# A change to a kernel

A Trainium2 kernel in raw Bass. Each change is traced through the code before it is run; then its result is given, and at the end why.

## The inputs

From the reference program:

~~~python
kernel_name = 'mk_sandwich_d1_jaxref_r8_6a6fe5'
~~~

The reference program's inputs, by name, type and shape:

~~~text
L0_attn_x: float32 [4, 512, 128]
L0_attn_w_qkv: float32 [384, 128]
L0_attn_w_out: float32 [128, 128]
L0_ffn_router_w: float32 [128, 8]
L0_ffn_w1: float32 [8, 128, 128]
L0_ffn_w2: float32 [8, 128, 128]
L0_ffn_shared_gate_up: float32 [128, 256]
L0_ffn_shared_down: float32 [128, 128]
L0_ffn_shared_gate_w: float32 [128, 1]
~~~

## The kernel

This version passes the check below. Parts that the changes do not touch are left out, as marked.

~~~python
import math
from contextlib import ExitStack
import concourse.bass as bass
from concourse import mybir
F32 = mybir.dt.float32
F32R = mybir.dt.float32r
U32 = mybir.dt.uint32
ACT = mybir.ActivationFunctionType
ALU = mybir.AluOpType
AX = mybir.AxisListType
P = 128
B, T, D = 4, 512, 128
NT = T // P
HT = NT // 2
TH = T // 2
# ... lines 16 to 18 left out
KEYS = 64
# ... lines 20 to 23 left out
E = 8
# ... lines 25 to 28 left out
ADDED = 4
# ... lines 30 to 34 left out
C_VM = C_ONE + G * HG
C_IO = C_VM + 2
C_END = C_IO + E
def hidden_bank(n):
    if n == E + 4:
# ... lines 40 to 50 stand in the diff
    return "yb" if scalar_k(b, k) else "ya", NT * mine.index((b, k)) + tiles
def made(b, k):
# ... lines 53 to 58 stand in the diff
            return ctx.enter_context(nc.sbuf_tensor(name, shape, dt))
        def sem(name):
            return ctx.enter_context(nc.semaphore(name))
        cst = sb("cst", [P, C_END])
        sel = sb("sel", [P, G, 8, 32], F32R)
        X = sb("X", [P, B, NT, D])
        XP = sb("XP", [P, B, NT, D])
        XN = sb("XN", [P, 2, NT, D])
# ... lines 67 to 89 left out
        XH = sb("XH", [P, B, T], F32R)
        XL = sb("XL", [P, B, T], F32R)
        w1n = sb("w1n", [P, E, D])
        w1h = sb("w1h", [P, E, D], F32R)
        w1l = sb("w1l", [P, E, D], F32R)
        w2n = sb("w2n", [P, E, D])
# ... lines 96 to 103 left out
        th = XN[:].rearrange("p n t d -> p n (t d)")
        hs = Pr[:].rearrange("p n j q -> p n (j q)")
        acc = X
        Tm = sb("Tm", [P, 3, NT, D])
        FO = XN
        LG = sb("LG", [P, B, NT, RC])
        DL = sb("DL", [P, B, NT, E + 1])
        EX = sb("EX", [P, B, NT, E + 1])
        EZ = sb("EZ", [P, B, NT])
# ... lines 113 to 116 left out
        CW = sb("CW", [P, B, NT, E])
        nmx = sb("nmx", [P, B, 3, NT])
        SG = sb("SG", [P, B, NT])
        mh = sb("mh", [P, B, NT])
        ST = sb("ST", [P, 4, B, NT, 6])
        MV = sb("MV", [P, 4, B, NT, 2])
        VE = sb("VE", [P, 4, B, NT])
        RS = sb("RS", [P, 4, B, NT])
        NM = sb("NM", [P, 4, B, NT])
# ... lines 126 to 128 left out
        ps = [ctx.enter_context(nc.psum_tensor(f"bank{i}", [P, 512], F32)) for i in range(8)]
        S1, S2 = ps[0:2], ps[2:4]
        PA, PBk = ps[4], ps[5]
        PC, PD = ps[6], ps[7]
        names = ("yz selz ld_cst ld_wqkv ld_wout ld_w1 ld_w2 ld_gu ld_dwn ld_rw "
                 "selr kones vzero vones mzero nhalf_set base_set "
# ... lines 135 to 141 stand in the diff
        ld_xp = [sem(f"ld_xp{b}") for b in range(B)]
        st, ag, ve, pw, nm = ([sem(f"{n}{k}") for k in range(4)] for n in ("st", "ag", "ve", "pw", "nm"))
        stored = [sem(f"stored{b}") for b in range(B)]
        ld_x0 = [sem(f"ld_x0_{h}") for h in range(2)]
# ... lines 146 to 152 left out
        def bank(t, n, w=P):
# ... lines 154 to 160 left out
        def wait_made(engine, b, k):
            name, value = made(b, k)
            engine.wait_ge(S[name], value)
        def wait_weighted(engine, m):
            name, value = weighted(m)
            engine.wait_ge(S[name], value)
        block = ctx.enter_context(nc.Block())
        @block.sync
        def _(sp):
            sp.dma_start(XP[:, 0, HT:NT], xp_v[0][:, HT:NT]).then_inc(ld_x0[1], 16)
            sp.dma_start(wqkv_n[:], w_qkvT.rearrange("d (c n) -> d c n", c=3)).then_inc(S["ld_wqkv"], 16)
            sp.dma_start(XP[:, 1], xp_v[1]).then_inc(ld_xp[1], 16)
            for b in range(2, B):
                sp.dma_start(XP[:, b], xp_v[b]).then_inc(ld_xp[b], 16)
# ... lines 175 to 212 left out
            for h in range(2):
                sp.wait_ge(S["fo"], HT * (h + 1))
                sp.dma_start(out_v[B - 1][:, HT * h:HT * (h + 1)],
                             FO[:, (B - 1) % 2, HT * h:HT * (h + 1)]).then_inc(stored[B - 1], 16)
# ... lines 217 to 219 left out
        def _(pool):
# ... lines 221 to 230 left out
            def w_low(lo, full, hi, hs_, n, signal):
                pool.wait_ge(hs_, n)
                nc.gpsimd.tensor_tensor(lo, full, hi.bitcast(F32), ALU.subtract).then_inc(signal, 1)
# ... lines 234 to 241 left out
            def router_exp(b):
                pool.wait_ge(S["base_set"], 2)
                pool.wait_ge(S["dl"], 2 * (b + 1))
# ... lines 245 to 251 stand in the diff
                pool.wait_ge(ld_x[b], 16)
                nc.gpsimd.tensor_tensor(TR[:, b], TR[:, b], X[:, b], ALU.add).then_inc(S["tr"], NT)
            def powers_0(h):
                t0, t1 = HT * h, HT * (h + 1)
# ... lines 256 to 259 left out
                nc.gpsimd.tensor_tensor(RS[:, 0, 0, t0:t1], VE[:, 0, 0, t0:t1], nhalf[:, t0:t1],
                                        ALU.pow).then_inc(pw[0], 1)
            def powers(k, b):
                pool.wait_ge(ve[k], b + 2 if k == 0 else b + 1)
                nc.gpsimd.tensor_tensor(RS[:, k, b], VE[:, k, b], nhalf[:], ALU.pow).then_inc(pw[k], 1)
            def router_low():
                w_low(rwl, rwn[:], rwh, S["rwhs"], 1, S["rwls"])
            def shared_low():
                w_low(gul[:], gun[:], guh[:], S["guhs"], 1, S["guls"])
# ... lines 269 to 279 stand in the diff
                nc.gpsimd.tensor_tensor(RS[:, 3, B - 1, t0:t1], VE[:, 3, B - 1, t0:t1], nhalf[:, t0:t1],
                                        ALU.pow).then_inc(pw[3], 1)
# ... lines 282 to 289 left out
            for i in range(B):
# ... lines 291 to 299 left out
                if i == B - 1:
                    add_weighted(0)
# ... lines 302 to 304 left out
            for b in range(B - 1):
                powers(3, b)
                if b == 0:
                    powers(1, B - 1)
                    add_rows(B - 1)
# ... lines 310 to 317 stand in the diff
            mm, tp = nc.tensor.matmul, nc.tensor.transpose
            def warm_up(n, width, to=S1[0]):
                for _ in range(n):
                    mm(to[:, 0:width], Y[:, 0], Y[:].rearrange("p t d -> p (t d)")[:, 0:width], start=True, stop=True)
            def split3(out_, wh, wl, vh, vl):
                mm(out_, wh, vh, start=True, stop=False)
                mm(out_, wl, vh, start=False, stop=False)
                return mm(out_, wh, vl, start=False, stop=True)
            def x_T_0(h):
# ... lines 327 to 333 stand in the diff
                pe.wait_ge(S["xT"], h + 1)
                if h == 0:
                    pe.wait_ge(S["ld_wqkv"], 16)
                t0, t1 = TH * h, TH * (h + 1)
                mm((PD, S2[1])[h][:, 0:KH], wqkv_n[:, 1], xT[:, t0:t1:2], start=True, stop=True).then_inc(S["kc"], 1)
                mm((PC, S2[0])[h][:, 0:TH], wqkv_n[:, 0], xT[:, t0:t1], start=True, stop=True).then_inc(S["qc"], 1)
            def select_k_0(h):
# ... lines 341 to 344 left out
                for g in range(G):
                    o = (PA, PBk)[h][0:MROW, g * KH:(g + 1) * KH]
                    mm(o, sel[:, g, 4:7], kch[:, KH * h:KH * (h + 1)], start=True, stop=False)
                    i = mm(o, sel[:, g, 5:8], kcl[:, KH * h:KH * (h + 1)], start=False, stop=True)
                i.then_inc(S["ks_ps"], 1)
            def select_q_0(h, pair):
                pe.wait_ge(S["qh"], h + 1)
                pe.wait_ge(S["ql"], h + 1)
                for j in range(2):
                    o = ((PC, PD), S2)[h][pair][0:MROW, j * TH:(j + 1) * TH]
                    mm(o, sel[:, 2 * pair + j, 0:3], qch[:, TH * h:TH * (h + 1)], start=True, stop=False)
                    i = mm(o, sel[:, 2 * pair + j, 2:5], qcl[:, TH * h:TH * (h + 1)], start=False, stop=True)
                i.then_inc(S["qs_ps"], 1)
            def x_T(b):
                if b == 1:
                    pe.wait_ge(S["ks"], 1)
                else:
                    pe.wait_ge(S["kl"], b + 1)
# ... lines 363 to 369 stand in the diff
                pe.wait_ge(S["xT"], b + 2)
                pe.wait_ge(*((S["ks"], 2) if b == 1 else (S["vb"], 2 * b)))
                mm(PBk[:], wqkv_n[:, 0], xT[:], start=True, stop=True).then_inc(S["qc"], 1)
            def k_project(b):
                pe.wait_ge(S["xT"], b + 2)
                mm(PA[:, 0:KB], wqkv_n[:, 1], xT[:, 0:T:2], start=True, stop=True).then_inc(S["kc"], 1)
            def values(b):
                pe.wait_ge(*((S["ql"], b + 2) if b else (S["qs_a"], 2)))
                pe.wait_ge(S["xk"], b + 1)
                for s in range(NT):
                    i = mm((PBk if b else PD)[:, s * P:(s + 1) * P], xk[:, s], wqkv_n[:, 2], start=True, stop=True)
                i.then_inc(S["v_ps"], 1)
            def scores_q(b, s, halves=(0, 1)):
                for half in halves:
                    n = (b * NT + s) * 2 + half
                    if b == 0:
                        pe.wait_ge(S["qs_a"], 2 * (s // HT) + half + 1)
                        pe.wait_ge(S["kb_d"], HG * (s // HT + 1))
# ... lines 388 to 392 left out
                    for j in range(2):
                        g = 2 * half + j
                        i = mm(S1[n % 2][:, j * 256:(j + 1) * 256], Qs[0:MROW, b % 2, g, s * P:(s + 1) * P],
# ... lines 396 to 540 left out
            def hidden(n, wh, wl, b):
                if b == 0:
                    if n == 0:
                        pe.wait_ge(S["vb"], 2 * B)
                        pe.wait_ge(S["kl"], B + 1)
                        pe.wait_ge(S["yc"], B - 2)
                        pe.wait_ge(S["lg"], B - 3)
                    elif n == 3:
                        pe.wait_ge(S["hp"], 1)
                    elif n >= 2:
                        wait_made(pe, 0, max(n - 4, -1))
                elif n < E + 5:
                    if n == E + 2:
                        pe.wait_ge(S["ex"], 8 * B)
                    elif n == E + 3:
# ... lines 556 to 558 left out
                elif n == E + 7:
                    wait_weighted(pe, E)
                else:
                    c, m = divmod(n - 3, E + 2)
                    if m == 1:
                        pe.wait_ge(S["hp"], c + 1)
                    else:
                        wait_made(pe, c, max(m - 2, -1))
                split3(ps[hidden_bank(n)][:], wh, wl, XH[:, b], XL[:, b]).then_inc(S["h"], 1)
            def outputs(n, lhs, w):
                if n < E + 1:
                    if n == 0:
                        pe.wait_ge(S["ex"], 8 * (B - 1))
                    elif n == 1:
                        pe.wait_ge(S["yc"], B - 1)
                    else:
                        wait_weighted(pe, n - 2)
                elif n < E + 4:
# ... lines 577 to 589 stand in the diff
                    pe.wait_ge(S["guhs"], 1)
                    pe.wait_ge(S["guls"], 1)
                hidden((E + 2) * b, guh[:, 0], gul[:, 0], b)
            def up(b):
                hidden((E + 2) * b + 1, guh[:, 1], gul[:, 1], b)
            def expert_h(b, e):
# ... lines 596 to 598 left out
                hidden((E + 2) * b + 2 + e, w1h[:, e], w1l[:, e], b)
            def shared_o(b):
                pe.wait_ge(S["hp"], b + 1)
                if b == 0:
                    pe.wait_ge(S["ld_dwn"], 16)
                outputs((E + 1) * b, (hs0 if b == 0 else hs)[:, 3], dwn[:])
            def expert_o(b, e):
                wait_made(pe, b, e)
# ... lines 607 to 612 stand in the diff
            output_T(i - 1)
            moe_in(i - 2)
            scores_k(i, 0, (0,))
# ... lines 616 to 620 left out
            shared_o(0)
# ... lines 622 to 649 left out
            expert_h(0, 7)
            router(i - 1)
            expert_o(0, 6)
# ... lines 653 to 659 stand in the diff
                shared_o(b)
# ... lines 661 to 667 stand in the diff
                    if b == 1 and e == 6:
# ... lines 669 to 685 stand in the diff
            def k_high_0(h):
                act.wait_ge(S["kc"], h + 1)
                A(kch[:, KH * h:KH * (h + 1)], (PD, S2[1])[h][:, 0:KH], ACT.Copy).then_inc(S["kh"], 1)
            def q_high_0(h):
                act.wait_ge(S["qc"], h + 1)
                A(qch[:, TH * h:TH * (h + 1)], (PC, S2[0])[h][:, 0:TH], ACT.Copy, scale=QSCALE).then_inc(S["qh"], 1)
            def k_rows_0(h):
                act.wait_ge(S["ks_ps"], h + 1)
                A(Ks[0:MROW, :, KH * h:KH * (h + 1)], (PA, PBk)[h][0:MROW, :].rearrange("p (g n) -> p g n", g=G),
                  ACT.Copy).then_inc(S["ks"], 1)
            def q_rows_0(h, pair):
                act.wait_ge(S["qs_ps"], 2 * h + pair + 1)
                A(Qs[0:MROW, 0, 2 * pair:2 * pair + 2, TH * h:TH * (h + 1)],
# ... lines 699 to 705 stand in the diff
                for t in tiles:
                    A(XN[:, b % 2, t], XP[:, b, t], ACT.Identity, scale=RS[:, 0, b, t:t + 1],
                      bias=NM[:, 0, b, t:t + 1]).then_inc(S["xn"], 1)
            def x_copy(b):
# ... lines 710 to 712 left out
                A(xT[:], PA[:], ACT.Copy).then_inc(S["xT"], 1)
            def max_rows(b, groups=(0, 1)):
# ... lines 715 to 717 left out
                for g in groups:
                    A(Qs[MROW:P, b % 2, g], PC[MROW:P, 0:T], ACT.Copy).then_inc(S["mev_a"], 1)
            def q_high(b):
# ... lines 721 to 725 left out
                A(qch[:], PBk[:], ACT.Copy, scale=QSCALE).then_inc(S["qh"], 1)
            def k_high(b):
# ... lines 728 to 732 left out
                A(kch[:], PA[:, 0:KB], ACT.Copy).then_inc(S["kh"], 1)
            def o_copy(b):
# ... lines 735 to 737 left out
                A(oT[:], PD[:], ACT.Copy).then_inc(S["oTs"], 1)
# ... lines 739 to 743 left out
            def v_blocks(b):
# ... lines 745 to 751 left out
                for j in range(2):
                    A(o[:, :, j * HD:(j + 1) * HD], v[:, :, j], ACT.Copy,
                      scale=cst[:, C_VM + j:C_VM + j + 1]).then_inc(S["vb"], 1)
# ... lines 755 to 760 left out
            def exps(b, s, halves=(0, 1)):
                for half in halves:
# ... lines 763 to 766 left out
                    A(Pr[:, n % 4], bank(S2[s2_bank(n)], 4), ACT.Exp).then_inc(S["ex"], 1)
            def normalise_3(b, tiles=range(NT)):
                act.wait_ge(nm[2], b + 1)
                if b >= 1:
                    act.wait_ge(S["x3T_ps"], b)
                for t in tiles:
                    A(X3[:, t], TR[:, b, t], ACT.Identity, scale=RS[:, 2, b, t:t + 1],
                      bias=NM[:, 2, b, t:t + 1]).then_inc(S["x3n"], 1)
            def x3_high(b):
                act.wait_ge(S["x3T_ps"], b + 1)
                A(XH[:, b], x3_bank(b)[:], ACT.Copy).then_inc(S["x3h"], 1)
            def key_ones():
                A(kone[MROW:P], cst[MROW:P, C_ONE:C_ONE + G * HG].rearrange("p (g h) -> p g h", g=G).unsqueeze(3)
                  .to_broadcast([P - MROW, G, HG, KEYS]), ACT.Copy).then_inc(S["kones"], 1)
            def router_high():
                act.wait_ge(S["ld_rw"], 32)
                act.wait_ge(S["rwz"], 1)
                A(rwh, rwn[:], ACT.Copy).then_inc(S["rwhs"], 1)
            def shared_high():
                act.wait_ge(S["ld_gu"], 16)
                A(guh[:], gun[:], ACT.Copy).then_inc(S["guhs"], 1)
            def experts_high():
                act.wait_ge(S["ld_w1"], 16)
                A(w1h[:], w1n[:], ACT.Copy).then_inc(S["w1hs"], 1)
            def router_exp(b):
                act.wait_ge(S["dl"], 2 * (b + 1))
                A(EX[:, b, :, 0:E], DL[:, b, :, 0:E], ACT.Exp).then_inc(S["ez"], 1)
                A(EX[:, b, :, E:E + 1], DL[:, b, :, E:E + 1], ACT.Exp, scale=-1.0).then_inc(S["ez"], 1)
            act.wait_ge(S["nhalf_set"], 1)
            A(warm[:], nhalf[:, 0:1], ACT.Exp)
            act.wait_ge(S["ld_cst"], 16)
            act.wait_ge(S["selz"], 1)
# ... lines 799 to 807 stand in the diff
            k_rows_0(0)
            k_high_0(1)
# ... lines 810 to 856 left out
            def tanh(k):
# ... lines 858 to 863 left out
                A(th[:, m % 2], ps[hidden_bank(n)][:], ACT.Tanh, scale=0.5).then_inc(S["th_s"], 1)
            def silu(b, k):
                n = (E + 2) * b + (0 if k < 0 else k + 2)
                act.wait_ge(S["h"], n + 1)
                if b == 1 and k < 3:
                    act.wait_ge(S["pv"], NT * B)
                elif b == 0:
                    act.wait_ge(S["ys"], k - 1)
                elif k < 0:
                    act.wait_ge(S["ys"], (E + 1) * (b - 1) + 1)
                elif k >= 3:
                    act.wait_ge(S["ys"], (E + 1) * b + k - 1)
                else:
                    last = max(e for e in range(E) if e % 3 == k)
                    act.wait_ge(S["ys"], (E + 1) * (b - 1) + last + 2)
                A((hs0 if b == 0 else hs)[:, k % 3 if k >= 0 else 3], ps[hidden_bank(n)][:],
                  ACT.Silu).then_inc(S["sh"], 1)
            def weight(b, k):
                n = (E + 1) * b + k + 1
                act.wait_ge(S["ys"], n + 1)
                if k < 0:
                    act.wait_ge(S["sg"], b + 1)
                    act.wait_ge(S["tr"], NT * (b + 1))
                else:
                    act.wait_ge(S["cw"], b + 2)
                    if b >= 1:
                        act.wait_ge(S["fa"], b)
                for t in range(NT):
                    A(acc[:, b, t] if k < 0 else Tm[:, k // 2, t], ps[output_bank(n)][:, t * P:(t + 1) * P], ACT.Copy,
                      scale=SG[:, b, t:t + 1] if k < 0 else CW[:, b, t, k:k + 1]).then_inc(S["yb"], 1)
            def last_shift():
                b = B - 1
# ... lines 896 to 901 stand in the diff
                    act.wait_ge(stored[b - 2], 16)
                for t in range(t0, t1):
                    act.wait_ge(S["f1"], NT * b + t + 1)
                    A(FO[:, b % 2, t], acc[:, b, t], ACT.Identity, bias=mh[:, b, t:t + 1]).then_inc(S["f2"], 1)
# ... lines 906 to 916 left out
            weight(0, -1)
# ... lines 918 to 924 left out
            weight(0, 1)
# ... lines 926 to 928 left out
            silu(0, 4)
            weight(0, 3)
            silu(0, 5)
            normalise_3(i - 1, (3,))
            o_copy(i)
            silu(0, 6)
# ... lines 935 to 941 stand in the diff
                silu(b, 0)
                weight(b, -1)
                for k in range(1, E):
# ... lines 945 to 959 stand in the diff
            def spread(k, b, tiles, t0=0, t1=NT):
                for t in range(t0, t1):
                    V.bn_stats(ST[:, k, b, t], tiles[t]).then_inc(st[k], 1)
            def gather(k, b, t0=0, t1=NT):
                for t in range(t0, t1):
                    dve.wait_ge(st[k], NT * b + t + 1)
                    V.bn_aggr(MV[:, k, b, t], ST[:, k, b, t]).then_inc(ag[k], 1)
                dve.wait_ge(ag[k], NT * b + t1)
                V.tensor_scalar(VE[:, k, b, t0:t1], MV[:, k, b, t0:t1, 1], EPS, None, ALU.add).then_inc(ve[k], 1)
# ... lines 969 to 979 stand in the diff
                V.tensor_tensor(kcl[:, n0:n1], (PD, S2[1])[h][:, 0:KH], kch[:, n0:n1].bitcast(F32),
                                ALU.subtract).then_inc(S["kl"], 1)
            def q_low_0(h):
                t0, t1 = TH * h, TH * (h + 1)
                dve.wait_ge(S["qh"], h + 1)
                V.scalar_tensor_tensor(out=qcl[:, t0:t1], in0=(PC, S2[0])[h][:, 0:TH], scalar=QSCALE,
                                       in1=qch[:, t0:t1].bitcast(F32),
                                       op0=ALU.mult, op1=ALU.subtract).then_inc(S["ql"], 1)
            def k_blocks_0(h, heads):
                dve.wait_ge(S["ks"], h + 1)
                for j in heads:
                    V.tensor_scalar(Kb[0:MROW, 0, :, HT * h:HT * (h + 1), j],
                                    Ks[0:MROW, :, KH * h:KH * (h + 1)].bitcast(F32)
                                    .rearrange("p g (s k) -> p g s k", k=KEYS),
                                    cst[0:MROW, C_HM + j:C_HM + j + 1], None, ALU.mult).then_inc(S["kb_d"], 1)
            def neg_mean(k, b):
                dve.wait_ge(pw[k], b + 2 if k == 0 else b + 1)
                V.scalar_tensor_tensor(out=NM[:, k, b], in0=MV[:, k, b, :, 0], scalar=-1.0, in1=RS[:, k, b],
                                       op0=ALU.mult, op1=ALU.mult).then_inc(nm[k], 1)
            def stats_0(h):
                dve.wait_ge(ld_x0[h], 16)
                stats(0, 0, [XP[:, 0, t] for t in range(NT)], HT * h, HT * (h + 1))
            def spread_x(b):
                dve.wait_ge(ld_xp[b], 16)
                spread(0, b, [XP[:, b, t] for t in range(NT)])
            def q_low(b):
# ... lines 1006 to 1010 left out
                V.scalar_tensor_tensor(out=qcl[:], in0=PBk[:], scalar=QSCALE, in1=qch[:].bitcast(F32),
                                       op0=ALU.mult, op1=ALU.subtract).then_inc(S["ql"], 1)
# ... lines 1013 to 1039 left out
            def max_split(b):
# ... lines 1041 to 1045 left out
                V.tensor_tensor(Mq[:, b % 2, :, MROW + H:P], negm[:, b % 2],
                                Mq[:, b % 2, :, MROW:MROW + H].bitcast(F32), ALU.subtract).then_inc(S["mq"], 1)
            def divide(b, c):
# ... lines 1049 to 1052 left out
                V.tensor_tensor(O[:, b % 2, 2 * c:2 * c + 2].rearrange("p s (j two d) -> p (s j) two d", two=2, d=HD),
                                o[:, :, 0:2 * HD].rearrange("p j (two d) -> p j two d", two=2),
                                rden[:, b % 2, c].unsqueeze(3).to_broadcast([P, H, 2, HD]),
                                ALU.mult).then_inc(S["on"], 1)
            def spread_y(b):
                dve.wait_ge(S["yc"], b + 1)
# ... lines 1059 to 1062 left out
            def x3_low(b):
                dve.wait_ge(S["x3h"], b + 1)
                V.tensor_tensor(XL[:, b], x3_bank(b)[:], XH[:, b].bitcast(F32), ALU.subtract).then_inc(S["x3l"], 1)
            def logits(b):
                dve.wait_ge(S["rt"], b + 1)
                V.tensor_reduce(LG[:, b], x3_bank(b)[:, 0:NT * 2 * RC].rearrange("p (t two c) -> p t c two", t=NT, two=2),
                                AX.X, ALU.add).then_inc(S["lg"], 1)
            def largest_logit(b):
                dve.wait_ge(S["lg"], b + 1)
                V.tensor_reduce(nmx[:, b, 0], LG[:, b, :, 0:E], AX.X, ALU.max, negate=True).then_inc(S["nx"], 1)
            def below_largest(b):
                dve.wait_ge(S["nx"], b + 1)
                V.tensor_tensor(DL[:, b, :, 0:E], LG[:, b, :, 0:E], nmx[:, b, 0].unsqueeze(2).to_broadcast([P, NT, E]),
                                ALU.add).then_inc(S["dl"], 1)
                V.tensor_copy(DL[:, b, :, E:E + 1], LG[:, b, :, E:E + 1]).then_inc(S["dl"], 1)
            def wide(a):
# ... lines 1079 to 1085 stand in the diff
                V.reciprocal(SG[:, b], EZ[:, b]).then_inc(S["sg"], 1)
                V.reciprocal(nmx[:, b, 2], nmx[:, b, 1]).then_inc(S["iv"], 1)
            def probabilities(b):
                dve.wait_ge(S["iv"], b + 1)
                V.tensor_tensor(PB[:, b], EX[:, b, :, 0:E], wide(nmx[:, b, 2]), ALU.mult).then_inc(S["pb"], 1)
            def largest_two(b):
                dve.wait_ge(S["pb"], b + 1)
                for t in range(NT):
                    V.max(M8[:, b, t], PB[:, b, t]).then_inc(S["m8"], 1)
            def their_experts(b):
                for t in range(NT):
                    dve.wait_ge(S["m8"], NT * b + t + 1)
                    V.max_index(I8[:, b, t], M8[:, b, t], PB[:, b, t]).then_inc(S["i8"], 1)
            def chosen(b):
                dve.wait_ge(S["i8"], NT * (b + 1))
                iota = cst[:, C_IO:C_IO + E].unsqueeze(1).to_broadcast([P, NT, E])
                for j in range(2):
                    V.tensor_tensor(EQ[:, b, j], iota, wide(I8[:, b, :, j]), ALU.is_equal).then_inc(S["eq"], 1)
            def combine(b):
                dve.wait_ge(S["eq"], 2 * (b + 1))
                V.tensor_tensor(EQ[:, b, 0], EQ[:, b, 0], EQ[:, b, 1], ALU.add).then_inc(S["eqs"], 1)
# ... lines 1107 to 1113 stand in the diff
            V.memset(Y[:], 0.0).then_inc(S["yz"], 1)
            V.memset(sel[:].bitcast(F32), 0.0).then_inc(S["selz"], 1)
            V.memset(Mq[:].bitcast(F32), 0.0).then_inc(S["mzero"], 1)
# ... lines 1117 to 1125 stand in the diff
            neg_mean(0, 1)
            dve.wait_ge(S["ld_cst"], 16)
            k_blocks_0(0, (0, 1))
# ... lines 1129 to 1182 left out
            def accumulate(b, k):
                n = (E + 1) * b + k + 1
# ... lines 1185 to 1192 stand in the diff
                    dve.wait_ge(S[name], value)
                    V.scalar_tensor_tensor(out=acc[:, b, t], in0=ps[output_bank(n)][:, t * P:(t + 1) * P],
# ... lines 1195 to 1222 stand in the diff
                if h == 0:
                    dve.wait_ge(S["trm"], NT)
                    dve.wait_ge(stored[b - 2], 16)
                for t in range(HT * h, HT * (h + 1)):
                    dve.wait_ge(S["cen"], t + 1)
                    V.scalar_tensor_tensor(out=FO[:, b % 2, t], in0=acc[:, b, t], scalar=RS[:, 3, b, t:t + 1],
                                           in1=TR[:, b, t], op0=ALU.mult, op1=ALU.add).then_inc(S["fo"], 1)
            def finish(b, t0=0, t1=NT):
                done = 2 * b + (2 if t0 else 0)
                dve.wait_ge(pw[3], b + (2 if t0 else 1))
                V.tensor_tensor(mh[:, b, t0:t1], MV[:, 3, b, t0:t1, 0], RS[:, 3, b, t0:t1],
                                ALU.mult).then_inc(S["mh_s"], 1)
                for t in range(t0, t1):
                    V.scalar_tensor_tensor(out=acc[:, b, t], in0=acc[:, b, t], scalar=RS[:, 3, b, t:t + 1],
                                           in1=TR[:, b, t], op0=ALU.mult, op1=ALU.add).then_inc(S["f1"], 1)
                    if t == t0:
                        dve.wait_ge(S["mh_s"], done + 1)
                        V.tensor_tensor(mh[:, b, t0:t1], NM[:, 1, b, t0:t1], mh[:, b, t0:t1],
                                        ALU.subtract).then_inc(S["mh_s"], 1)
            def silu_0(k):
                n, m = (0, 0) if k < 0 else (k + 2, k + 1)
                dve.wait_ge(S["th_s"], m + 1)
                if k >= 3:
                    dve.wait_ge(S["ys"], k - 1)
                V.scalar_tensor_tensor(out=hs0[:, k % 3 if k >= 0 else 3], in0=th[:, m % 2], scalar=1.0,
                                       in1=ps[hidden_bank(n)][:], op0=ALU.add, op1=ALU.mult).then_inc(S["sh0"], 1)
            def gated(b):
                n = (E + 2) * b + 1
                dve.wait_ge(S["h"], n + 1)
                wait_made(dve, b, -1)
                h_ = (hs0 if b == 0 else hs)[:, 3]
                V.scalar_tensor_tensor(out=h_, in0=h_, scalar=0.5 if b == 0 else 1.0, in1=ps[hidden_bank(n)][:],
                                       op0=ALU.mult, op1=ALU.mult).then_inc(S["hp"], 1)
# ... lines 1256 to 1278 left out
            accumulate(0, 0)
# ... lines 1280 to 1283 left out
            accumulate(0, 2)
# ... lines 1285 to 1293 left out
            accumulate(0, 4)
# ... lines 1295 to 1298 left out
            accumulate(0, 6)
            gated(1)
            accumulate(0, 7)
            add_other(0)
# ... lines 1303 to 1309 stand in the diff
                    spread_r(B - 1)
                    gather(2, B - 1)
                accumulate(b, 2)
                if b == 1:
# ... lines 1314 to 1317 left out
                    largest_two(B - 2)
                    their_experts(B - 2)
# ... lines 1320 to 1333 stand in the diff
                    probabilities(B - 1)
                    largest_two(B - 1)
                    their_experts(B - 1)
                    chosen(B - 1)
                    combine(B - 1)
                    expert_weights(B - 1)
# ... lines 1340 to 1357 stand in the diff
    import numpy as np
    c = np.zeros((P, C_END), np.float32)
    eye = np.eye(P, dtype=np.float32)
# ... lines 1361 to 1366 left out
    for j in range(2):
        half = (p // KEYS == j).astype(np.float32)
        c[:, C_VM + j] = half
# ... lines 1370 to 1400 left out
~~~

## The check

Each version is built for the chip and then run in the instruction-level simulator with its race detector on. The run must end, and the outputs must be finite and agree with the reference within bounds. A version can fail by a data race, a semaphore race, a deadlock, NaN or inf, wrong values, a read of memory that it has not written, or a refusal by the build. The simulator fills memory that was never written with NaN and refuses most reads of bytes that still belong to an earlier tile.

## Change 1, to the kernel above

~~~diff
--- before.py
+++ after.py
@@ -40,11 +40,15 @@
         return 1
     return 4 + n % 2 if n < E + 2 else (2, 4, 3)[(n - E - 2) % 3]
 def output_bank(m, tile=0):
-    if m == (E + 1) * B - 1 and tile >= HT:
-        return 0
     return (3, 0)[m % 2] if m < E + 1 else 5 + (m - E - 1) % 3
 def scalar_k(b, k):
-    return k in ((-1, 1, 3) if b == B - 1 else (-1, 1, 3, 5))
+    return k in (-1, 1, 3, 5)
+LAST_SCALAR = (1, 3, 5, E + 1, E + 3)
+def last_waits(u, tiles=HT):
+    mine = [v for v in range(2 * E) if (v in LAST_SCALAR) == (u in LAST_SCALAR)]
+    return "b3" if u in LAST_SCALAR else "a3", HT * mine.index(u) + tiles
+def last_slot(u):
+    return u % 3, TH * (u // 3 % 2)
 def weighted(m, tiles=NT):
     b, k = m // (E + 1), m % (E + 1) - 1
     mine = [(c, j) for c in range(B) for j in range(-1, E) if scalar_k(c, j) == scalar_k(b, k)]
@@ -53,6 +57,8 @@
     if b == 0:
         return ("sh0", k + 2) if k < TANH else ("sh", k - TANH + 1)
     return "sh", E - TANH + (E + 1) * (b - 1) + k + 2
+def sign(b):
+    return -1.0 if b == B - 1 else 1.0
 def program(nc, x, w_qkvT, w_outT, router_w, w1, w2, gate_up, down, gate_w, xp, consts, out):
     with ExitStack() as ctx:
         def sb(name, shape, dt=F32):
@@ -135,7 +141,7 @@
                  "w1hs w1ls guhs guls rwhs rwls rwz rwsz "
                  "xn xT_ps xT qc xk qh ql kc kh kl v_ps vb qs_ps qs_a ks_ps ks kb_d "
                  "s1 mx mq mT_ps mev_a mev_d s2 ex pv avc at rd on oT_ps oTs y yr tr x3n x3T_ps x3h x3l rt lg "
-                 "nx dl ez sm iv pb m8 i8 eq eqs cw sg "
+                 "nx dl ez sm iv pb m8 i8 eq eqs cw sg xn0 h3 s3 y3 a3 b3 p3 f3 "
                  "yc h th_s sh0 sh hp ys ya yb pa fa f1 f2 mh_s fo cen trm").split()
         S = {n: sem(n) for n in names}
         ld_x = [sem(f"ld_x{b}") for b in range(B)]
@@ -245,7 +251,7 @@
                 nc.gpsimd.tensor_tensor(EX[:, b], base[:], DL[:, b], ALU.pow).then_inc(S["ez"], 2)
             def add_rows(b):
                 pool.wait_ge(pw[1], b + 1)
-                pool.wait_ge(S["xn"], NT * (b + 1))
+                pool.wait_ge(*((S["xn"], NT * b) if b else (S["xn0"], NT)))
                 nc.gpsimd.tensor_tensor(TR[:, b], Y[:], RS[:, 1, b].unsqueeze(2).to_broadcast([P, NT, D]),
                                         ALU.mult).then_inc(S["yr"], 1)
                 pool.wait_ge(S["yr"], b + 1)
@@ -269,11 +275,17 @@
             def experts_low():
                 w_low(w1l[:], w1n[:], w1h[:], S["w1hs"], 1, S["w1ls"])
             def add_weighted(b):
-                for j in (1, 2) if b < B - 1 else (1,):
+                for j in (1, 2):
                     pool.wait_ge(S["yb"], weighted((E + 1) * b + 2 * j + 2)[1])
                     if j == 2:
                         pool.wait_ge(S["pa"], 2 * b + 1)
                     nc.gpsimd.tensor_tensor(Tm[:, 0], Tm[:, 0], Tm[:, j], ALU.add).then_inc(S["pa"], 1)
+            def last_add(h, j):
+                t0, t1 = HT * h, HT * (h + 1)
+                pool.wait_ge(S["b3"], last_waits(E * h + 2 * j + 1)[1])
+                if j == 2:
+                    pool.wait_ge(S["p3"], 1)
+                nc.gpsimd.tensor_tensor(Tm[:, 0, t0:t1], Tm[:, 0, t0:t1], Tm[:, j, t0:t1], ALU.add).then_inc(S["p3"], 1)
             def powers_last(h):
                 t0, t1 = HT * h, HT * (h + 1)
                 pool.wait_ge(ve[3], B + h)
@@ -310,8 +322,12 @@
                     powers(2, B - 1)
                 if b == 1:
                     router_exp(B - 1)
-                add_weighted(b + 1)
+                if b < B - 2:
+                    add_weighted(b + 1)
+            last_add(0, 1)
+            last_add(0, 2)
             powers_last(0)
+            last_add(1, 1)
             powers_last(1)
         @block.tensor
         def _(pe):
@@ -327,7 +343,7 @@
                 if h == 0:
                     pe.wait_ge(S["ld_cst"], 16)
                 for t in range(HT):
-                    pe.wait_ge(S["xn"], HT * h + t + 1)
+                    pe.wait_ge(S["xn0"], HT * h + t + 1)
                     i = tp((PA, PBk)[h][:, t * P:(t + 1) * P], XN[:, 0, HT * h + t], ident)
                 i.then_inc(S["xT_ps"], 1)
             def qkv_0(h):
@@ -363,7 +379,7 @@
                 if b >= 3:
                     pe.wait_ge(S["yc"], b - 2)
                 for t in range(NT):
-                    pe.wait_ge(S["xn"], NT * b + t + 1)
+                    pe.wait_ge(S["xn"], NT * (b - 1) + t + 1)
                     i = tp(PA[:, t * P:(t + 1) * P], XN[:, b % 2, t], ident)
                 i.then_inc(S["xT_ps"], 1)
             def q_project(b):
@@ -577,13 +593,9 @@
                     pe.wait_ge(*((S["sh"], made(0, E - 1)[1]), (S["avc"], NT * B), (S["oTs"], B))[n - E - 1])
                 else:
                     wait_weighted(pe, n - 3)
-                if n == (E + 1) * B - 1:
-                    pe.wait_ge(S["yc"], B)
                 for s in range(NT):
                     i = mm(ps[output_bank(n, s)][:, s * P:(s + 1) * P], lhs[:, s * P:(s + 1) * P], w,
                            start=True, stop=True)
-                    if n == (E + 1) * B - 1 and s == HT - 1:
-                        i.then_inc(S["ys"], 1)
                 i.then_inc(S["ys"], 1)
             def gate(b):
                 if b == 0:
@@ -607,6 +619,29 @@
                 if b == 0 and e == 0:
                     pe.wait_ge(S["ld_w2"], 16)
                 outputs((E + 1) * b + 1 + e, (hs0 if b == 0 else hs)[:, e % 3], w2n[:, e])
+            def last_h(u):
+                j, c = last_slot(u)
+                if u < 2:
+                    wait_made(pe, *((B - 2, E - 1), (B - 1, -1))[u])
+                elif u == 2:
+                    pe.wait_ge(S["hp"], B)
+                else:
+                    pe.wait_ge(S["s3"], u - 2)
+                e, t0 = u % E, TH * (u // E)
+                split3(ps[(4, 3, 2)[j]][:, 0:TH], w1h[:, e], w1l[:, e], XH[:, B - 1, t0:t0 + TH],
+                       XL[:, B - 1, t0:t0 + TH]).then_inc(S["h3"], 1)
+            def last_o(u):
+                pe.wait_ge(S["s3"], u + 1)
+                if u < 3:
+                    wait_weighted(pe, (E + 1) * (B - 1) - 2 + u)
+                else:
+                    name, value = last_waits(u - 3)
+                    pe.wait_ge(S[name], value)
+                j, c = last_slot(u)
+                for s in range(HT):
+                    i = mm(ps[(6, 7, 5)[j]][:, s * P:(s + 1) * P], hs[:, j, c + s * P:c + (s + 1) * P],
+                           w2n[:, u % E], start=True, stop=True)
+                i.then_inc(S["y3"], 1)
             i = B - 1
             max_T(i)
             gate(0)
@@ -653,7 +688,7 @@
             gate(1)
             up(1)
             expert_o(0, 7)
-            for b in range(1, B):
+            for b in range(1, B - 1):
                 if b == 1:
                     project(B - 1)
                 expert_h(b, 0)
@@ -661,7 +696,7 @@
                 for e in range(E):
                     if e + 1 < E:
                         expert_h(b, e + 1)
-                    elif b + 1 < B:
+                    else:
                         gate(b + 1)
                         up(b + 1)
                     expert_o(b, e)
@@ -669,17 +704,17 @@
                         moe_in(B - 1)
                     if b == 1 and e == 7:
                         router(B - 1)
+            last_h(0)
+            shared_o(B - 1)
+            for u in range(2 * E):
+                if u + 1 < 2 * E:
+                    last_h(u + 1)
+                last_o(u)
         @block.scalar
         def _(act):
             A = nc.scalar.activation
             act.dma_start(XP[:, 0, 0:HT], xp_v[0][:, 0:HT]).then_inc(ld_x0[0], 16)
             act.dma_start(cst[:], consts).then_inc(S["ld_cst"], 16)
-            def normalise_x_0(h):
-                act.wait_ge(nm[0], h + 1)
-                act.wait_ge(ld_x0[h], 16)
-                for t in range(HT * h, HT * (h + 1)):
-                    A(XN[:, 0, t], XP[:, 0, t], ACT.Identity, scale=RS[:, 0, 0, t:t + 1],
-                      bias=NM[:, 0, 0, t:t + 1]).then_inc(S["xn"], 1)
             def x_copy_0(h):
                 act.wait_ge(S["xT_ps"], h + 1)
                 A(xT[:, TH * h:TH * (h + 1)], (PA, PBk)[h][:, 0:TH], ACT.Copy).then_inc(S["xT"], 1)
@@ -699,7 +734,7 @@
                   ((PC, PD), S2)[h][pair][0:MROW, :].rearrange("p (g n) -> p g n", g=2),
                   ACT.Copy).then_inc(S["qs_a"], 1)
             def normalise_x(b, tiles=range(NT)):
-                act.wait_ge(nm[0], b + 2)
+                act.wait_ge(nm[0], b)
                 act.wait_ge(ld_xp[b], 16)
                 if b >= 2:
                     act.wait_ge(S["xT_ps"], b)
@@ -799,9 +834,7 @@
             eye = ident.rearrange("p (c g) -> p g c", g=G).unsqueeze(2).to_broadcast([P, G, 2, 32])
             A(sel[:, :, 0:2], eye, ACT.Copy).then_inc(S["selr"], 1)
             A(sel[:, :, 4:8:2], eye, ACT.Copy).then_inc(S["selr"], 1)
-            normalise_x_0(0)
             x_copy_0(0)
-            normalise_x_0(1)
             k_high_0(0)
             q_high_0(0)
             x_copy_0(1)
@@ -896,6 +929,29 @@
                 act.wait_ge(ve[2], B)
                 for t in range(NT):
                     A(TR[:, b, t], TR[:, b, t], ACT.Identity, bias=NM[:, 1, b, t:t + 1]).then_inc(S["trm"], 1)
+            def centre(h):
+                b = B - 1
+                act.wait_ge(ag[3], NT * b + HT * (h + 1))
+                for t in range(HT * h, HT * (h + 1)):
+                    A(acc[:, b, t], acc[:, b, t], ACT.Identity, scale=-1.0,
+                      bias=MV[:, 3, b, t, 0:1]).then_inc(S["cen"], 1)
+            def last_silu(u):
+                act.wait_ge(S["h3"], u + 1)
+                j, c = last_slot(u)
+                if u < 3:
+                    act.wait_ge(S["ys"], (E + 1) * (B - 2) + 2 + max(e for e in range(E) if e % 3 == j))
+                elif u >= 6:
+                    act.wait_ge(S["y3"], u - 5)
+                A(hs[:, j, c:c + TH], ps[(4, 3, 2)[j]][:, 0:TH], ACT.Silu).then_inc(S["s3"], 1)
+            def last_weight(u):
+                b, k, t0 = B - 1, u % E, HT * (u // E)
+                act.wait_ge(S["y3"], u + 1)
+                act.wait_ge(S["cw"], b + 2)
+                act.wait_ge(S["fa"], b)
+                j, c = last_slot(u)
+                for s in range(HT):
+                    A(Tm[:, k // 2, t0 + s], ps[(6, 7, 5)[j]][:, s * P:(s + 1) * P], ACT.Copy,
+                      scale=CW[:, b, t0 + s, k:k + 1]).then_inc(S["b3"], 1)
             def finish_out(b, t0=0, t1=NT):
                 act.wait_ge(S["mh_s"], 2 * (b + 1) + (2 if t0 else 0))
                 if b >= 2:
@@ -935,7 +991,7 @@
             x3_high(i - 1)
             weight(0, 5)
             silu(0, 7)
-            for b in range(1, B):
+            for b in range(1, B - 1):
                 silu(b, -1)
                 if b == 1:
                     y_copy(B - 1)
@@ -945,15 +1001,24 @@
                     silu(b, k)
                     if k % 2 == 0 and scalar_k(b, k - 1):
                         weight(b, k - 1)
-                    if b == B - 1 and k == 5:
-                        finish_out(b - 1)
-                        last_shift()
                     if b == 1 and k in (5, 6):
                         normalise_3(B - 1, (2 * (k - 5), 2 * (k - 5) + 1))
                     if b == 1 and k == 7:
                         x3_high(B - 1)
-                if b < B - 1:
-                    finish_out(b - 1)
+                finish_out(b - 1)
+            silu(B - 1, -1)
+            last_silu(0)
+            weight(B - 1, -1)
+            for u in range(1, 2 * E):
+                last_silu(u)
+                if u - 1 in LAST_SCALAR:
+                    last_weight(u - 1)
+                if u == 5:
+                    finish_out(B - 2)
+                    last_shift()
+                if u == E + 4:
+                    centre(0)
+            centre(1)
         @block.vector
         def _(dve):
             V = nc.vector
@@ -969,11 +1034,11 @@
             def stats(k, b, tiles, t0=0, t1=NT):
                 spread(k, b, tiles, t0, t1)
                 gather(k, b, t0, t1)
-            def neg_mean_0(h):
-                t0, t1 = HT * h, HT * (h + 1)
+            def normalise_0(h):
                 dve.wait_ge(pw[0], h + 1)
-                V.scalar_tensor_tensor(out=NM[:, 0, 0, t0:t1], in0=MV[:, 0, 0, t0:t1, 0], scalar=-1.0,
-                                       in1=RS[:, 0, 0, t0:t1], op0=ALU.mult, op1=ALU.mult).then_inc(nm[0], 1)
+                for t in range(HT * h, HT * (h + 1)):
+                    V.tensor_scalar(XN[:, 0, t], XP[:, 0, t], MV[:, 0, 0, t, 0:1], RS[:, 0, 0, t:t + 1],
+                                    ALU.subtract, ALU.mult).then_inc(S["xn0"], 1)
             def k_low_0(h):
                 n0, n1 = KH * h, KH * (h + 1)
                 dve.wait_ge(S["kh"], h + 1)
@@ -1079,7 +1144,7 @@
                 return a.unsqueeze(2).to_broadcast([P, NT, E])
             def router_sums(b):
                 dve.wait_ge(S["ez"], 2 * (b + 1))
-                V.tensor_scalar(EZ[:, b], EX[:, b, :, E], 1.0, None, ALU.add).then_inc(S["sm"], 1)
+                V.tensor_scalar(EZ[:, b], EX[:, b, :, E], 1.0, sign(b), ALU.add, ALU.mult).then_inc(S["sm"], 1)
                 V.tensor_reduce(nmx[:, b, 1], EX[:, b, :, 0:E], AX.X, ALU.add).then_inc(S["sm"], 1)
             def router_inverse(b):
                 dve.wait_ge(S["sm"], 2 * (b + 1))
@@ -1107,7 +1172,7 @@
             def expert_weights(b):
                 dve.wait_ge(S["eqs"], b + 1)
                 half = TANH if b == 0 else 0
-                for e0, e1, c in ((0, half, 0.5), (half, E, 1.0)):
+                for e0, e1, c in ((0, half, 0.5), (half, E, sign(b))):
                     if e1 > e0:
                         V.scalar_tensor_tensor(out=CW[:, b, :, e0:e1], in0=EQ[:, b, 0, :, e0:e1], scalar=c,
                                                in1=PB[:, b, :, e0:e1], op0=ALU.mult, op1=ALU.mult).then_inc(S["cw"], 1)
@@ -1117,9 +1182,9 @@
             V.memset(rws[:, 2].bitcast(F32), 0.0).then_inc(S["rwsz"], 1)
             stats_0(0)
             stats_0(1)
-            neg_mean_0(0)
+            normalise_0(0)
             spread_x(1)
-            neg_mean_0(1)
+            normalise_0(1)
             gather(0, 1)
             k_low_0(0)
             q_low_0(0)
@@ -1185,8 +1250,6 @@
                 dve.wait_ge(S["ys"], n + 1)
                 if k == 0:
                     dve.wait_ge(S["cw"], b + 2)
-                if b == B - 1 and k == ADDED + 1:
-                    dve.wait_ge(S["fa"], B)
                 before = max(j for j in range(-1, k) if j < 0 or not scalar_k(b, j))
                 for t in range(NT):
                     name, value = weighted(n - k + before, t + 1)
@@ -1195,28 +1258,41 @@
                                            scalar=CW[:, b, t, k:k + 1], in1=acc[:, b, t],
                                            op0=ALU.mult, op1=ALU.add).then_inc(S["ya"], 1)
             def add_other(b):
-                dve.wait_ge(S["pa"], 2 * (b + 1) - (b == B - 1))
-                dve.wait_ge(S["ya"], weighted((E + 1) * b + (ADDED if b == B - 1 else E - 1) + 1)[1])
+                dve.wait_ge(S["pa"], 2 * (b + 1))
+                dve.wait_ge(S["ya"], weighted((E + 1) * b + E)[1])
                 V.tensor_tensor(acc[:, b], acc[:, b], Tm[:, 0], ALU.add).then_inc(S["fa"], 1)
             def norm_out(b):
                 dve.wait_ge(S["ya"], weighted((E + 1) * b + E)[1])
                 dve.wait_ge(S["fa"], b + 1)
                 stats(3, b, [acc[:, b, t] for t in range(NT)])
-            def last_expert():
-                b, k, n = B - 1, E - 1, (E + 1) * B - 1
-                dve.wait_ge(S["ya"], weighted(n - 1)[1])
-                for h in range(2):
-                    dve.wait_ge(S["ys"], n + 1 + h)
-                    for t in range(HT * h, HT * (h + 1)):
-                        V.scalar_tensor_tensor(out=acc[:, b, t], in0=ps[output_bank(n, t)][:, t * P:(t + 1) * P],
-                                               scalar=CW[:, b, t, k:k + 1], in1=acc[:, b, t],
-                                               op0=ALU.mult, op1=ALU.add).then_inc(S["ya"], 1)
-                    dve.wait_ge(S["ya"], weighted(n, HT * (h + 1))[1])
-                    stats(3, b, [acc[:, b, t] for t in range(NT)], HT * h, HT * (h + 1))
-                    dve.wait_ge(ag[3], NT * b + HT * (h + 1))
-                    for t in range(HT * h, HT * (h + 1)):
-                        V.tensor_scalar(acc[:, b, t], acc[:, b, t], MV[:, 3, b, t, 0:1], None,
-                                        ALU.subtract).then_inc(S["cen"], 1)
+            def last_sum(u):
+                b, k, t0 = B - 1, u % E, HT * (u // E)
+                dve.wait_ge(S["y3"], u + 1)
+                if k == 0:
+                    dve.wait_ge(S["cw"], b + 2)
+                if u == E + ADDED + 1:
+                    dve.wait_ge(S["f3"], 2)
+                before = max([v for v in range(E * (u // E), u) if v not in LAST_SCALAR], default=None)
+                j, c = last_slot(u)
+                for s in range(HT):
+                    if before is None:
+                        name, value = weighted((E + 1) * b, t0 + s + 1)
+                    else:
+                        name, value = last_waits(before, s + 1)
+                    dve.wait_ge(S[name], value)
+                    V.scalar_tensor_tensor(out=acc[:, b, t0 + s], in0=ps[(6, 7, 5)[j]][:, s * P:(s + 1) * P],
+                                           scalar=CW[:, b, t0 + s, k:k + 1], in1=acc[:, b, t0 + s],
+                                           op0=ALU.mult, op1=ALU.add).then_inc(S["a3"], 1)
+            def last_other(h):
+                b, t0, t1 = B - 1, HT * h, HT * (h + 1)
+                dve.wait_ge(S["p3"], 2 + h)
+                dve.wait_ge(S["a3"], last_waits((E - 1, E + ADDED)[h])[1])
+                V.tensor_tensor(acc[:, b, t0:t1], acc[:, b, t0:t1], Tm[:, 0, t0:t1], ALU.add).then_inc(S["f3"], 1)
+            def last_norm(h):
+                b = B - 1
+                dve.wait_ge(S["f3"], h + 1)
+                dve.wait_ge(S["a3"], last_waits(E * h + E - 1)[1])
+                stats(3, b, [acc[:, b, t] for t in range(NT)], HT * h, HT * (h + 1))
             def last_out(h):
                 b = B - 1
                 dve.wait_ge(pw[3], B + h)
@@ -1303,7 +1379,7 @@
             norm_out(0)
             spread_y(B - 1)
             gather(1, B - 1)
-            for b in range(1, B):
+            for b in range(1, B - 1):
                 accumulate(b, 0)
                 if b == 1:
                     neg_mean(1, B - 1)
@@ -1320,14 +1396,8 @@
                     chosen(B - 2)
                     combine(B - 2)
                     expert_weights(B - 2)
-                if b == B - 1:
-                    finish(b - 1)
                 accumulate(b, 4)
-                if b < B - 1:
-                    finish(b - 1)
-                else:
-                    add_other(b)
-                    accumulate(b, 5)
+                finish(b - 1)
                 if b == 2:
                     router_sums(B - 1)
                     router_inverse(B - 1)
@@ -1340,18 +1410,30 @@
                 accumulate(b, 6)
                 if b == 1:
                     x3_low(B - 1)
-                if b + 1 < B:
-                    gated(b + 1)
-                if b == B - 1:
-                    last_expert()
-                else:
-                    accumulate(b, E - 1)
-                    add_other(b)
-                    norm_out(b)
+                gated(b + 1)
+                accumulate(b, E - 1)
+                add_other(b)
+                norm_out(b)
                 if b == 1:
                     logits(B - 1)
                     largest_logit(B - 1)
                     below_largest(B - 1)
+            last_sum(0)
+            last_sum(2)
+            finish(B - 2)
+            last_sum(4)
+            last_sum(6)
+            last_sum(7)
+            last_other(0)
+            last_norm(0)
+            last_sum(8)
+            last_sum(10)
+            last_sum(12)
+            last_other(1)
+            last_sum(13)
+            last_sum(14)
+            last_sum(15)
+            last_norm(1)
             last_out(0)
             last_out(1)
 def constants():
~~~

### Trace

1. Hunks in order.
- `output_bank` loses its tile case. `scalar_k` becomes uniform. `LAST_SCALAR`, `last_waits`, `last_slot` and `sign` appear.
- Semaphores xn0 h3 s3 y3 a3 b3 p3 f3 are added.
- Pool: `add_rows` waits change, `add_weighted` always makes two adds, and `last_add` works on halves of Tm.
- PE: `x_T_0` waits on xn0 and `x_T` counts xn from b-1. `last_h` uses banks 4, 3, 2 and `last_o` banks 6, 7, 5. The batch loop ends at B-2.
- ACT: `normalise_x_0` goes. `centre`, `last_silu`, `last_weight` and a new tail come in.
- DVE: `normalise_0` writes XN. The last batch's SG and CW change sign. `last_sum`, `last_other` and `last_norm` replace `last_expert`.

2. Is XN[:,0] made before it is read? `normalise_0(h)` runs `V.tensor_scalar(XN[:, 0, t], XP[:, 0, t], MV[...0:1], RS[...], ALU.subtract, ALU.mult)`, giving (x-mean)*rstd. RS comes from Pool under `pw[0] >= h+1`. MV was fenced by `dve.wait_ge(ag[k], NT * b + t1)`, and XP by `ld_x0[h]` in `stats_0`. Both scalars are fp32 [P,1] in SBUF, which the Trainium skill allows as per-partition operands of one dtype. PE waits xn0 at 1..4. ACT next writes this slot in `normalise_x(2)`, behind `xT_ps >= 2`, which means both halves of `x_T_0`. Closed.

3. Counts after that removal. nm[0] now gets one increment per `neg_mean(0,b)`, b=1..3, and `normalise_x` waits for b. xn gets 4 per batch from b=1, and `x_T(1)` waits 1..4, `x_T(3)` 9..12. `add_rows(3)` waits 12, `add_rows(0)` xn0 at 4. These agree. A use of xn in a left-out line cannot be inspected.

4. Sign. For b=3, EZ = -(1+ex), so SG is negative, and CW uses c=-1. acc is then -y with bn mean -m. `centre` computes -1*acc + MV = y-m. Variance is unaffected, and `last_out` gives acc*RS+TR. cw totals 5 after b=3 (two increments for b=0), matching `b + 2`. The values are right.

5. Weighted counts. yb: -1,1,3,5 for batches 0..2 give 48. `weight(3,-1)` brings 52, and `weighted(27)` is index 12, hence 52. ya: 0,2,4,6,7 for three batches give 60, and `weighted(26)` is index 14, hence 60. pa: two per batch, and `add_other(2)` waits 6. Pool calls `add_weighted(1)` and `(2)` in its loop; `add_weighted(0)` stands earlier. Agree.

6. Hidden banks. Units n=29,30,31 sit in banks 4,3,2. `last_h(0)` (bank 4) waits `made(2,7)`, which is n=29. `last_h(1)` (bank 3) waits `made(3,-1)`, the silu of n=30. `last_h(2)` (bank 2) waits hp 4, from `gated(3)` reading n=31. From u=3, `s3 >= u-2` means silu u-3 is complete: u=9 waits 7, u=15 waits 13. No collision.

7. Output banks. n=25,26,27 use 6,7,5. `last_o(0..2)` wait weighted 25,26,27. For u=3 the wait is a3 2 (unit 0), for u=4 b3 2 (unit 1), for u=14 b3 10 (unit 11). Each is the full HT count of the unit that last read that bank. Closed.

8. hs reuse. Slots are (u%3, half u//3%2), period 6. u=0,1,2 wait ys 26,27,25, the last expert_o of batch 2 with that e%3. The output index is 18+1+e, so ys is one more: e=6 gives 26. u=3..5 write the other half of those slots after these waits on the same queue. u=6 waits y3 1, which is `last_o(0)`. hs[:,3] is not touched by `last_o`. Closed.

9. Tm and the Pool sum. `LAST_SCALAR` gives Tm rows 0,1,2 in half 0 and 0,1 in half 1. `last_weight` waits `fa >= 3`, after `add_other(2)`, itself behind pa 6, so old Tm reads are over. `last_add(0,1)` waits b3 4 (units 1,3), `(0,2)` b3 6 and p3 1, `(1,1)` b3 10. `last_other` waits p3 2 and 3. Could the third p3 increment satisfy the wait for 2? Pool does `powers_last(0)` between, waiting ve[3] 4, which follows `last_other(0)`. It cannot.

10. a3 trips. The vector list is 0,2,4,6,7,8,10,12,13,14,15. `last_sum(0)` and `(8)` find before=None and wait yb 48+t+1, with t the absolute tile. `last_sum(2)` waits a3 1, then 2. `last_other(0)` and `last_norm(0)` wait 10, `last_other(1)` 16, `last_norm(1)` 22. `last_sum(13)` waits f3 2, and `ADDED` = 4 makes its trigger E+5=13. DVE read-after-write is therefore fenced by semaphores, as the Trainium skill's VectorE page demands.

11. Is there a cycle entering the tail? DVE stops at `gated(3)` until ACT's `silu(3,-1)`. ACT first needs `finish_out(1)`, whose `finish(1)` DVE runs after `accumulate(2,4)`, before `gated(3)`. PE issues gate and up of batch 3 before `expert_o(2,7)`, under `made(2,5)` and `made(2,6)`. `shared_o(3)` needs hp 4 and yb of n=24. All are reachable. Then `last_silu(0)` needs `last_h(0)`, which stands before `shared_o(3)`, and `weight(3,-1)` needs ys 28 from it.

12. Middle of the tail. At u=5 ACT waits for `finish(2)`, which follows `last_sum(2)`, needing y3 3. `last_o(2)` needs only s3 3 and yb 52, both earlier on ACT. `finish(2)` needs pw[3] 3, which Pool issues before `last_add`. `last_silu(6)` needs `last_h(6)`, issued before `last_o(5)`. `last_weight(5)` needs `last_o(5)`, gated by s3 6 and a3 4. No cycle.

13. End of the tail. `centre(0)` follows silu 12 and `last_weight(11)`. The latter needs `last_o(11)`, which waits `last_sum(8)`, which follows `last_norm(0)`. `last_norm(0)` needs b3 6 through Pool, from `last_weight(5)`, earlier on ACT. `last_sum(12)` needs silu 12, ahead of `centre(0)`. `last_add(1,1)` stands behind `powers_last(0)` and is met by `last_weight(11)`. `centre(1)` follows silu 15. `last_out(0)` follows `last_norm(1)`. Terminates.

14. acc of the last half-batches: `centre(h)` waits ag[3] 14 or 16, so bn_stats and the preceding sums are done. `last_out` waits cen t+1 and pw[3] 4 or 5. ve[3] becomes 4 and 5, as `powers_last` expects. FO slot 1 waits stored[1], and the store waits fo 2 and 4. Closed.

15. Build: no buffer grows. GpSimd touches only Tm, RS and VE, never PSUM. No refusal appears.

16. Nothing found fails. The riskiest new access is `last_o` overwriting a bank still being evacuated, closed by `last_waits(u - 3)`, with the bank handover closed by `wait_weighted(pe, (E + 1) * (B - 1) - 2 + u)`. Residual risk lies in left-out waits on xn or nm[0]. The forecast is a pass.

Verdict before the run: it passes the check (chance of passing: 86 in 100).

### Result

The version passed the check.

## Why change 1 passed

A near version failed with a data race:

~~~text
PsumBankConflict: PSUM bank conflict (core 0): PE WRITE(bank6) and the earlier DVE READ(bank6) both use PSUM bank 6, partitions 0-31, and nothing orders them: the earlier instruction is DVE instruction #420 and engine PE is only synchronized with DVE instructions through #409.
[cut]
~~~

From that version to this one (the hunks that bear on the fault; 3 others are left out):

~~~diff
--- before.py
+++ after.py
@@ -635,10 +635,10 @@
                 if u < 3:
                     wait_weighted(pe, (E + 1) * (B - 1) - 2 + u)
-                elif u >= 6:
-                    name, value = last_waits(u - 6)
+                else:
+                    name, value = last_waits(u - 3)
                     pe.wait_ge(S[name], value)
                 j, c = last_slot(u)
                 for s in range(HT):
-                    i = mm(ps[(6, 7, 5)[j]][:, c + s * P:c + (s + 1) * P], hs[:, j, c + s * P:c + (s + 1) * P],
+                    i = mm(ps[(6, 7, 5)[j]][:, s * P:(s + 1) * P], hs[:, j, c + s * P:c + (s + 1) * P],
                            w2n[:, u % E], start=True, stop=True)
                 i.then_inc(S["y3"], 1)
@@ -1281,5 +1281,5 @@
                         name, value = last_waits(before, s + 1)
                     dve.wait_ge(S[name], value)
-                    V.scalar_tensor_tensor(out=acc[:, b, t0 + s], in0=ps[(6, 7, 5)[j]][:, c + s * P:c + (s + 1) * P],
+                    V.scalar_tensor_tensor(out=acc[:, b, t0 + s], in0=ps[(6, 7, 5)[j]][:, s * P:(s + 1) * P],
                                            scalar=CW[:, b, t0 + s, k:k + 1], in1=acc[:, b, t0 + s],
                                            op0=ALU.mult, op1=ALU.add).then_inc(S["a3"], 1)
~~~

The easiest place to break is PSUM bank reuse among the sixteen half-batch outputs. `last_o(u)` writes `ps[(6, 7, 5)[j]]`, so every third unit returns to one bank, and that bank is read by DVE in `last_sum` or by ACT in `last_weight`. What keeps it right is `name, value = last_waits(u - 3)`: before u=3 PE waits a3 >= 2, which is both tiles of `last_sum(0)`.

The near version gave the units that share a bank its two column halves in turn (`c + s * P`) and waited only from `elif u >= 6:`, on `last_waits(u - 6)`. Units 3 and 5 had no wait on the DVE readers of units 0 and 2. Its message names a PE write to bank 6 and an earlier DVE read of bank 6, unordered. The pair is likely `last_o(3)` against `last_sum(0)`; the message gives DVE #420 but no source line.

The message names the bank and the partitions, and the Trainium skill's PSUM page gives the rule behind it: two engines collide on one bank and 32-partition quadrant even at disjoint columns. Splitting columns therefore gives no protection. With the shorter distance the split is also unnecessary, and both the write and the DVE read now use columns `s * P`. The first three units are held by `wait_weighted(pe, (E + 1) * (B - 1) - 2 + u)`, which stands in both versions.

On a chip. No chip run of this version is shown, and a pass in the simulator leaves that open.

The trace in hindsight. The forecast was right. Step 7 decided it: banks 6, 7, 5, with a3 2 for u=3, b3 2 for u=4 and b3 10 for u=14, all of which recount correctly. Step 16 named the same line as the riskiest. One statement is false but harmless: step 15 says that GpSimd touches only Tm, RS and VE, while `add_rows` also touches TR, Y and X and `router_exp` EX and DL, none of them in PSUM. The other counts hold too: ya 60, yb 52, ys 26, 27 and 25, a3 10, 16 and 22. The pass settles for the simulator the doubt in steps 3 and 16 about left-out waits on xn or nm[0], and step 15's incomplete semaphore list. Step 4's two cw increments for b=0 rest on `TANH`, whose value is not printed, though `b + 2` agrees with it.

To carry over. When a change cuts an output into halves that share PSUM banks, check that each matmul waits for the last reader of the whole bank on the same quadrant, because disjoint columns do not separate two engines.
